# A change to a kernel

A Trainium2 kernel in raw Bass. Each change is traced through the code before it is run; then its result is given, and at the end why.

## The inputs

The reference program's inputs, by name, type and shape:

~~~text
x: float32 [2048, 512]
adj: float32 [2048, 2048]
L0_gnn_adj_scaling_factor: float32 []
L0_gnn_weight: float32 [512, 512]
L0_gnn_wgt_alpha: float32 []
L0_gnn_act_alpha: float32 []
L0_gnn_act_alpha2: float32 []
L1_gnn_W1: float32 [512, 64]
L1_gnn_W2: float32 [64, 64]
L1_gnn_W3: float32 [512, 64]
L1_gnn_U1_0: float32 [512, 512]
L1_gnn_U1_1: float32 [512, 512]
L1_gnn_U2_0: float32 [512, 512]
L1_gnn_U2_1: float32 [512, 512]
L1_gnn_gamma: float32 [512]
L1_gnn_beta: float32 [512]
~~~

## The kernel

This version passes the check below. Parts that the changes do not touch are left out, as marked.

~~~python
import numpy as np
import concourse.bass as bass
from concourse import mybir
from contextlib import ExitStack
F32, F16, I32 = mybir.dt.float32, mybir.dt.float16, mybir.dt.int32
ALU, ACT, AX = mybir.AluOpType, mybir.ActivationFunctionType, mybir.AxisListType
P = 128
N, D, DA = 2048, 512, 64
T = N // P
KC = D // P
G = 4
NG = T // G
CH = 512
NC = N // CH
ROUND = 12582912.0
EPS = 1e-5
SX, SW, SA, SV = 2.0 ** 10, 2.0 ** 8, 2.0 ** 10, 2.0 ** 8
LOG_SE = 13 * float(np.log(2.0))
E_TOP = 8200.0
TOP_P = 0.9
Z_P, PHI_P = 1.2816, 0.1755
SEARCH = (7, 6)
E_LOW = 0.25
BISECT = 42
NEVER = 0
AIM = ((3.0, 3.0), (4.0, 3.0, 3.0))
OVERSHOOT = 0.15
OPEN = 1
R_GROUPS = 3
R_BEHIND = 2
R_FIRST = T - R_GROUPS * (G // 2) - R_BEHIND
R_HI = 2 + 2 * T
R_ALL = R_HI + T
R_CUTS = (0, 4, 18, 25, 29, 43, R_ALL)
class Chain:
    def __init__(self, eng, sem, base=0):
        self.eng, self.sem, self.base, self.n = eng, sem, base, 0
    def __call__(self, ins, behind=0):
        self.n += 1
        ins.then_inc(self.sem, 1)
        self.eng.wait_ge(self.sem, self.base + self.n - behind)
    def free(self, ins):
        self.n += 1
        ins.then_inc(self.sem, 1)
def build(nc, x, adjT, scal, w, W1T, W2, W3, U10, U11, U20, U21, gamma, beta, out):
    ctx = ExitStack()
    with ctx:
        def sb(name, shape, dt):
            return ctx.enter_context(nc.sbuf_tensor(name, shape, dt))
        def bank(name):
            return ctx.enter_context(nc.psum_tensor(name, [P, CH], F32))
        def sem(name):
            return ctx.enter_context(nc.semaphore(name))
        def dram(name, shape, dt):
            return nc.dram_tensor(name, shape, dt, kind="Internal").ap()
# ... lines 56 to 63 left out
        XR = sb("XR", [P, T, 2, D], F16)
        VR = sb("VR", [P, T, 2, D], F16)
        x_all = XR[:, :, :, :].rearrange("p t h d -> p t (h d)").bitcast(F32)
        E = sb("E", [P, 2 * G, N], F32)
# ... lines 68 to 70 left out
        EC = sb("EC", [P, 2, 2, CH], F16)
        ET = sb("ET", [P, 2, T, P], F16)
        AT = sb("AT", [P, 2, T, P], F16)
        WS = sb("WS", [P, N], F32)
        UW = sb("UW", [P, KC, 2, D], F16)
        WPK = sb("WPK", [P, KC, 2, 2, P], F16)
        gam = sb("gam", [P, D], F32)
        bet = sb("bet", [P, D], F32)
        XF = sb("XF", [P, D], F32)
        XHL = sb("XHL", [P, 2, D], F16)
        XT = sb("XT", [P, 2, KC, P], F16)
        PKf = sb("PKf", [P, 2 * P], F32)
        UO = sb("UO", [P, D], F32)
        RT = sb("RT", [P, D], F32)
        VHL = sb("VHL", [P, 2, D], F16)
        AD = sb("AD", [P, D], F32)
        ident = sb("ident", [P, P], F16)
# ... lines 88 to 90 left out
        sc = sb("sc", [P, 32], F32)
        mv = sb("mv", [P, T, 2], F32)
        st6 = sb("st6", [P, 4, 6], F32)
        rstd = sb("rstd", [P, T], F32)
# ... lines 95 to 110 left out
        fq = sb("fq", [P, 4], F32)
        frs = rstd
        ZT = Khl[:, 0, 0:2 * D].bitcast(F32)
        fin_y = [E[:, 2 * h, :].rearrange("p (t d) -> p t d", t=G) for h in range(2)]
        fin_x = [E[:, 2 * h + 1, :].rearrange("p (t d) -> p t d", t=G) for h in range(2)]
        mean_w = PKf[:, 0:P]
        sup = E[:, 0:2, :].rearrange("p a n -> p (a n)").bitcast(F16).rearrange("p (t d) -> p t d", t=T)
        U10p = E[:, 2, :].bitcast(F16).rearrange("p (k h d) -> p k h d", k=KC, h=2)
        U11p = E[:, 3, :].bitcast(F16).rearrange("p (k h d) -> p k h d", k=KC, h=2)
        raw = E[:, 4:6, :]
        misc = E[:, 6, :].rearrange("p (a d) -> p a d", a=4)
        X1T, tmp = misc[:, 0, :], misc[:, 1, :]
        xq = misc[:, 2, 0:D // 2].bitcast(F16)
        wq = E[:, 7, 0:N // 2].bitcast(F16).rearrange("p (k d) -> p k d", k=KC)
        w1t = E[0:DA, 7, N // 2:N // 2 + D]
        w2s = E[0:DA, 7, N // 2 + D:N // 2 + D + DA]
        w3s = misc[:, 3, 0:KC * DA].rearrange("p (k d) -> p k d", k=KC)
        w_raw = ET[:, :, :, :].rearrange("p h t c -> p (h t c)").bitcast(F32).rearrange("p (k d) -> p k d", k=KC)
        u_raw = WS[:, :].rearrange("p (k d) -> p k d", k=KC)
        u_parts = (U10p, U11p, UW, AT[:, :, :, :].rearrange("p h t c -> p (h t c)")
                   .rearrange("p (k h d) -> p k h d", k=KC, h=2))
        LB = [bank("LB0"), bank("LB1")]
        TB = [bank("TB0"), bank("TB1")]
        AB, RB, XB, UB = bank("AB"), bank("RB"), bank("XB"), bank("UB")
        xb16 = XB[:, :].bitcast(F16)
        (s_const, s_ident, s_scal, s_win, s_uin, s_wsmall, s_gb, s_xin, s_vmean, s_wstat, s_wvar, s_lnvar, s_quantw, s_wscale,
         s_uscaled, s_upart_h, s_upart_l, s_u21out, s_lnpow, s_xq, s_xqT, s_xqTc, s_mm1, s_sup, s_w12, s_wpk) = [sem(n) for n in (
            "s_const", "s_ident", "s_scal", "s_win", "s_uin", "s_wsmall", "s_gb", "s_xin", "s_vmean", "s_wstat", "s_wvar", "s_lnvar",
            "s_quantw", "s_wscale", "s_uscaled", "s_upart_h", "s_upart_l", "s_u21out", "s_lnpow", "s_xq", "s_xqT", "s_xqTc",
            "s_mm1", "s_sup", "s_w12", "s_wpk")]
        s_raw, s_ah, s_al, s_mm2, s_atout, s_x1, s_x1out, s_var, s_pow = [sem(n) for n in (
            "s_raw", "s_ah", "s_al", "s_mm2", "s_atout", "s_x1", "s_x1out", "s_var", "s_pow")]
        s_xf, s_xh, s_xl, s_xout, s_xT, s_xTc, s_u, s_ue, s_uout, s_v, s_ve, s_vh, s_vl, s_vout, \
            s_pk, s_pkc, s_pklo = [sem(n) for n in (
                "s_xf", "s_xh", "s_xl", "s_xout", "s_xT", "s_xTc", "s_u", "s_ue", "s_uout",
                "s_v", "s_ve", "s_vh", "s_vl", "s_vout", "s_pk", "s_pkc", "s_pklo")]
        s_lf, s_lc, s_sq, s_max, s_exp, s_gvar, s_gsig, s_lnu, s_u0, s_any, s_kept = [
            sem(n) for n in ("s_lf", "s_lc", "s_sq", "s_max", "s_exp", "s_gvar", "s_gsig", "s_lnu",
                             "s_u0", "s_any", "s_kept")]
        s_eh, s_el, s_ecfree, s_tf, s_tfree, s_et, s_a = [sem(n) for n in (
            "s_eh", "s_el", "s_ecfree", "s_tf", "s_tfree", "s_et", "s_a")]
        s_atinh, s_atinl, s_rh, s_adin, s_r, s_re, s_rsum, s_rout, s_xr, s_vr, s_u21in = [sem(n) for n in (
            "s_atinh", "s_atinl", "s_rh", "s_adin", "s_r", "s_re", "s_rsum", "s_rout", "s_xr", "s_vr", "s_u21in")]
        s_zin, s_y, s_yout, s_fvar, s_frs, s_res, s_out = [sem(n) for n in (
            "s_zin", "s_y", "s_yout", "s_fvar", "s_frs", "s_res", "s_out")]
        s_finx, s_finy = ([sem(f"{n}{h}") for h in range(2)] for n in ("s_finx", "s_finy"))
        c_dve, c_act, c_pool = sem("c_dve"), sem("c_act"), sem("c_pool")
        opened = [s_a, s_et, s_lc, s_sq, s_mm1, s_y, s_yout, s_pkc, s_pklo, s_re, s_rout, s_sup,
                  s_tf, s_ue, s_uout, s_ve, s_vl, s_vout, s_x1out, s_xl, s_xqT, s_xqTc]
        block = ctx.enter_context(nc.Block())
        def weights_src(u):
            return u.rearrange("(k p) d -> p k d", p=P)
        def step_order(s, logits, terms, r_tiles, pairs, r_behind):
            logits(s, 0)
            terms(s, 0)
            logits(s, 1)
            r_tiles(s)
            for g in range(NG):
                if g + 1 < NG:
                    terms(s, g + 1)
                if 1 <= g <= R_BEHIND:
                    r_behind(s, r_of(g, 0) - 1)
                pairs(s, g)
        def r_of(g, p):
            return R_FIRST + g * (G // 2) + min(g, R_BEHIND) + p if g < R_GROUPS else None
        def nothing(s, g):
            pass
        @block.sync
        def _(sp):
            sp.dma_start(w_raw, weights_src(w)).then_inc(s_win, 16)
            sp.dma_start(sc[:, 0:4], scal.partition_broadcast(P)).then_inc(s_scal, 16)
            sp.dma_start(x_all, x.rearrange("(t p) d -> p t d", p=P)).then_inc(s_xin, 16)
            sp.dma_start(w1t, W1T).then_inc(s_wsmall, 16)
            sp.dma_start(w2s, W2).then_inc(s_wsmall, 16)
            sp.dma_start(w3s, W3.rearrange("(k p) d -> p k d", p=P)).then_inc(s_wsmall, 16)
            sp.dma_start(raw[:, 0, :], adjT[0]).then_inc(s_raw, 16)
            sp.dma_start(gam[:, :], gamma.partition_broadcast(P)).then_inc(s_gb, 16)
            sp.dma_start(bet[:, :], beta.partition_broadcast(P)).then_inc(s_gb, 16)
            for n, u in enumerate((U10, U11, U20, U21)):
                sp.wait_ge(s_upart_h, n)
                sp.wait_ge(s_upart_l, n)
                sp.dma_start(u_raw, weights_src(u)).then_inc(s_uin, 16)
            sp.wait_ge(s_upart_h, 4)
            sp.wait_ge(s_upart_l, 4)
            sp.dma_start(u21_d, u_parts[3]).then_inc(s_u21out, 16)
            def l0_stores(t):
                sp.wait_ge(s_x1, t + 1)
                sp.dma_start(x1_d[t], X1T).then_inc(s_x1out, 16)
            def x_store(n, t):
                sp.wait_ge(s_xl, n + 1 + OPEN)
                sp.dma_start(x_parts[t], XHL[:, :, :]).then_inc(s_xout, 16)
            def post0_stores(t):
                x_store(t, t)
                sp.wait_ge(s_ue, t + 1 + OPEN)
                sp.dma_start(xu10_d[t], UO[:, :]).then_inc(s_uout, 16)
                sp.wait_ge(s_vl, t + 1 + OPEN)
                sp.dma_start(v_parts[t], VHL[:, :, :]).then_inc(s_vout, 16)
            def adj_in(t):
                sp.wait_ge(s_raw, 16 * t)
                sp.wait_ge(s_ah, t - 1)
                sp.wait_ge(s_al, t - 1)
                sp.dma_start(raw[:, t % 2, :], adjT[t]).then_inc(s_raw, 16)
            def at_out(t):
                sp.wait_ge(s_ah, t + 1)
                sp.wait_ge(s_al, t + 1)
                sp.dma_start(adj_parts[t], AT[:, :, :, :].rearrange("p h t c -> p h (t c)")).then_inc(s_atout, 16)
# ... lines 217 to 228 left out
            def at_hi_in(s, t):
                sp.wait_ge(s_rh, t + s * T)
                sp.dma_start(AT[:, 0, :, :].rearrange("p t c -> p (t c)"), adj_parts[t, :, 0]).then_inc(s_atinh, 16)
            def at_lo_in(s, t):
                sp.wait_ge(s_r, t + s * T)
                sp.dma_start(AT[:, 1, :, :].rearrange("p t c -> p (t c)"), adj_parts[t, :, 1]).then_inc(s_atinl, 16)
            def ad_in(s, t):
                sp.wait_ge(s_rsum, t + s * T)
                sp.dma_start(AD[:, :], (z0_d if s else xu10_d)[t]).then_inc(s_adin, 16)
            def r_store(s, t):
                if s == 0:
                    sp.wait_ge(s_vl, t + T + 1 + OPEN)
                    sp.dma_start(v_parts[t], VHL[:, :, :]).then_inc(s_vout, 16)
                else:
                    sp.wait_ge(s_rsum, t + T + 1)
                    sp.dma_start(z1_d[t], RT[:, :]).then_inc(s_rout, 16)
            def r_tiles(s):
                at_hi_in(s, 0)
                at_lo_in(s, 0)
                ad_in(s, 0)
                with sp.Fori(1, R_FIRST + 1) as t:
                    at_hi_in(s, t)
                    at_lo_in(s, t)
                    ad_in(s, t)
                    r_store(s, t - 1)
            def z_in(t):
                sp.wait_ge(s_y, t + OPEN)
                sp.wait_ge(s_rout, 16 * t + 16 + OPEN)
                sp.dma_start(ZT, z1_d[t]).then_inc(s_zin, 16)
            def y_store(t):
                sp.wait_ge(s_y, t + 1 + OPEN)
                sp.dma_start(z1_d[t], UO[:, :]).then_inc(s_yout, 16)
            def z0_store(t):
                sp.wait_ge(s_ue, t + T + 1 + OPEN)
                sp.dma_start(z0_d[t], UO[:, :]).then_inc(s_uout, 16)
            def fin_in(b, y=True, x=True):
                if b >= 2:
                    sp.wait_ge(s_out, 16 * (b - 1))
                rows = slice(G * b, G * b + G)
                if x:
                    sp.dma_start(fin_x[b % 2], x1_d[rows].rearrange("t p d -> p t d")).then_inc(s_finx[b % 2], 16)
                if y:
                    sp.wait_ge(s_yout, 16 * G * (b + 1) + OPEN)
                    sp.dma_start(fin_y[b % 2], z1_d[rows].rearrange("t p d -> p t d")).then_inc(s_finy[b % 2], 16)
            def fin_out(b):
                sp.wait_ge(s_res, b + 1)
                sp.dma_start(out[G * b:G * b + G].rearrange("t p d -> p t d"), fin_y[b % 2]).then_inc(s_out, 16)
# ... lines 276 to 305 left out
            def r_behind(s, r):
                at_hi_in(s, r + 1)
                at_lo_in(s, r + 1)
                ad_in(s, r + 1)
                r_store(s, r)
# ... lines 311 to 334 left out
        def _(pool):
# ... lines 336 to 355 left out
            for n in range(4):
                pool.wait_ge(s_upart_h, n + 1)
                q.tensor_tensor(u_parts[n][:, :, 1, :], u_raw, u_parts[n][:, :, 0, :],
                                ALU.subtract).then_inc(s_upart_l, 1)
            def x_lo(n):
                pool.wait_ge(s_xf, n + 1)
                pool.wait_ge(s_xh, n + 1)
                q.tensor_tensor(XHL[:, 1, :], XF[:, :], XHL[:, 0, :], ALU.subtract).then_inc(s_xl, 1)
            def pk_lo(n, s, t, before, count):
                i = bass.ts(t, P)
                pool.wait_ge(s_pkc, n + 1 + OPEN)
                pool.wait_ge(before, count + OPEN)
                q.tensor_tensor(Plz[0:DA, i], PKf[0:DA, 0:P], Phh[0:DA, i], ALU.subtract).then_inc(s_pklo, 1)
                pool.wait_ge(s_pklo, 2 * n + 1 + OPEN)
                q.tensor_tensor(Khl[DA:P, s, i], PKf[DA:P, P:2 * P], Khl[DA:P, s, i], ALU.subtract).then_inc(s_pklo, 1)
                pool.wait_ge(s_pklo, 2 * n + 2 + OPEN)
            def v_lo(m):
                pool.wait_ge(s_vh, m + 1)
                q.tensor_tensor(VHL[:, 1, :], RT[:, :], VHL[:, 0, :], ALU.subtract).then_inc(s_vl, 1)
            def l0(t):
                pool.wait_ge(s_var, t + 1)
                q.tensor_tensor(sc[:, 14:15], sc[:, 13:14], powc[:, 0, 0:1], ALU.pow).then_inc(s_pow, 1)
            l0(0)
            x_lo(0)
# ... lines 380 to 386 left out
            def terms(s, g):
                pool.wait_ge(s_gvar, s * NG + g + 1)
                q.tensor_tensor(g4[:, 3, :], g4[:, 2, :], powc[:, 1, 0:G], ALU.pow).then_inc(s_gsig, 1)
            def r_sum(s, t):
                r = t + s * T
                pool.wait_ge(s_adin, 16 * r + 16)
                pool.wait_ge(s_re, r + 1 + OPEN)
                q.tensor_tensor(RT[:, :], RT[:, :], AD[:, :], ALU.add).then_inc(s_rsum, 1)
                if s == 0:
                    v_lo(T + r)
            def r_tiles(s):
                with pool.Fori(0, R_FIRST) as t:
                    r_sum(s, t)
            def e_lo(s, t, c):
                qq = t + s * T
                pool.wait_ge(s_eh, NC * qq + c + 1)
                q.tensor_tensor(EC[:, c % 2, 1, :], E[:, t % (2 * G), c * CH:(c + 1) * CH],
                                EC[:, c % 2, 0, :], ALU.subtract).then_inc(s_el, 1)
            def tile(s, g, i):
                t = g * G + i
# ... lines 407 to 426 left out
                else:
                    pool.wait_ge(s_zin, 16 * t + 16)
                    pool.wait_ge(s_ue, n + 1 + OPEN)
                    q.tensor_tensor(UO[:, :], UO[:, :], ZT, ALU.add).then_inc(s_y, 1)
                    if g == NG - 1:
                        pool.wait_ge(s_fvar, i + 1)
                        b = slice(i * G, i * G + G)
                        q.tensor_tensor(frs[:, b], frs[:, b], powc[:, 0, 0:G], ALU.pow).then_inc(s_frs, 1)
            def pairs(s, g):
                for i in range(G):
                    tile(s, g, i)
            step_order(0, nothing, terms, r_tiles, pairs, r_sum)
            step_order(1, nothing, terms, r_tiles, pairs, r_sum)
        @block.tensor
        def _(pe):
            mm, tr = nc.tensor.matmul, nc.tensor.transpose
            pe.wait_ge(s_ident, 6)
            pe.wait_ge(s_const, 5)
            pe.wait_ge(s_vmean, 1)
            mm(LB[0][:, 0:2], mean_w[:, :], sc[:, 5:7], start=True, stop=True).then_inc(s_wstat, 1)
            pe.wait_ge(s_wsmall, 48)
            for k in range(KC):
                i = mm(LB[1][:, k * DA:(k + 1) * DA], w1t[:, k * P:(k + 1) * P], w2s, start=True, stop=True)
            i.then_inc(s_w12, 1)
            pe.wait_ge(s_quantw, 1)
            with pe.Fori(0, T) as t:
                pe.wait_ge(s_xq, t + 1)
                pe.wait_ge(s_xqTc, t + OPEN)
                for k in range(KC):
                    i = tr(xb16[:, k * P:(k + 1) * P], xq[:, k * P:(k + 1) * P], ident[:, :])
                i.then_inc(s_xqT, 1)
                pe.wait_ge(s_xqTc, t + 1 + OPEN)
                pe.wait_ge(s_sup, t + OPEN)
                for k in range(KC):
                    i = mm(AB[:, :], XT[:, 0, k, :], wq[:, k, :], start=(k == 0), stop=(k == KC - 1))
                i.then_inc(s_mm1, 1)
            def adj_product_hi(t):
                pe.wait_ge(s_ah, t + 1)
                pe.wait_ge(s_x1, t)
                for j in range(T):
                    mm(AB[:, :], AT[:, 0, j, :], sup[:, j, :], start=(j == 0), stop=False)
                    mm(LB[0][:, 0:1], AT[:, 0, j, :], ones16[:, :], start=(j == 0), stop=False)
            def adj_product_lo(t):
                pe.wait_ge(s_al, t + 1)
                for j in range(T):
                    mm(AB[:, :], AT[:, 1, j, :], sup[:, j, :], start=False, stop=(j == T - 1))
                    i = mm(LB[0][:, 0:1], AT[:, 1, j, :], ones16[:, :], start=False, stop=(j == T - 1))
                i.then_inc(s_mm2, 1)
            def three(dst, hi, lo, whi, wlo, first=True, last=True):
                n = 0
                for a, b in ((hi, whi), (lo, whi), (hi, wlo)):
                    for k in range(KC):
                        i = mm(dst, a(k), b(k), start=(first and n == 0), stop=(last and n == 3 * KC - 1))
                        n += 1
                return i
            xh, xl = (lambda k: XT[:, 0, k, :]), (lambda k: XT[:, 1, k, :])
            def x_transposed(n):
                pe.wait_ge(s_xh, n + 1)
                pe.wait_ge(s_xl, n + 1 + OPEN)
                for h in range(2):
                    for k in range(KC):
                        i = tr(xb16[:, (h * KC + k) * P:(h * KC + k + 1) * P], XHL[:, h, k * P:(k + 1) * P], ident[:, :])
                i.then_inc(s_xT, 1)
            def pk_product(n):
                for w in range(2):
                    i = three(XB[:, w * P:(w + 1) * P], lambda k: WPK[:, k, w, 0, :], lambda k: WPK[:, k, w, 1, :], xh, xl)
                i.then_inc(s_pk, 1)
            def post0(n):
                pe.wait_ge(s_xTc, n + 1)
                pe.wait_ge(s_ue, n + OPEN)
                three(UB[:, :], xh, xl, lambda k: U10p[:, k, 0, :], lambda k: U10p[:, k, 1, :]).then_inc(s_u, 1)
                pe.wait_ge(s_ve, n + OPEN)
                three(RB[:, :], xh, xl, lambda k: U11p[:, k, 0, :], lambda k: U11p[:, k, 1, :]).then_inc(s_v, 1)
                pk_product(n)
            pe.wait_ge(s_upart_h, 3)
            pe.wait_ge(s_upart_l, 3)
            pe.wait_ge(s_wpk, 8)
            pe.wait_ge(s_sup, T + OPEN)
            adj_product_hi(0)
            adj_product_lo(0)
            with pe.Fori(1, T) as t:
                adj_product_hi(t)
                pe.wait_ge(s_pkc, t - 1 + OPEN)
                x_transposed(t - 1)
                adj_product_lo(t)
                post0(t - 1)
            pe.wait_ge(s_pkc, T - 1 + OPEN)
            x_transposed(T - 1)
            post0(T - 1)
            def logits_chunk(s, gq, t, c):
                m = NC * (t + s * T) + c
                if gq:
                    pe.wait_ge(s_lc, m - 1 + OPEN)
                elif c >= 2:
                    pe.wait_ge(s_lc, NC * t + c - 1 + OPEN)
                else:
                    pe.wait_ge(s_lc, NC * t + OPEN)
                keys = Khl[:, s, c * CH:(c + 1) * CH]
                mm(LB[c % 2][:, :], Phh[:, bass.ts(t, P)], keys, start=True, stop=False)
                mm(LB[c % 2][:, :], Plz[:, bass.ts(t, P)], keys, start=False, stop=True).then_inc(s_lf, 1)
            def logits(s, g):
                pe.wait_ge(s_pklo, 2 * T * (s + 1) + OPEN)
                if s + g == 0:
                    pe.wait_ge(s_x1, T)
                with pe.Fori(g * G, g * G + G) as t:
                    for c in range(NC):
                        logits_chunk(s, s * NG + g, t, c)
            def r_products(s, t, a, b):
# ... lines 535 to 537 left out
                for k in range(a, b):
                    if k == 0:
                        pe.wait_ge(s_atinh, 16 * r + 16)
                        pe.wait_ge(s_re, r + OPEN)
                    if k == R_HI:
                        pe.wait_ge(s_atinl, 16 * r + 16)
# ... lines 544 to 554 left out
            def r_tiles(s):
                pe.wait_ge(s_vr, 16 * (s + 1))
                with pe.Fori(0, R_FIRST) as t:
                    r_products(s, t, 0, R_ALL)
            def terms_transposed(s, g, qq, c):
                m = NC * qq + c
                pe.wait_ge(s_eh, m + 1)
                if s or g or c >= 2:
                    pe.wait_ge(s_et, m - 1 + OPEN)
                else:
                    pe.wait_ge(s_et, NC * qq + OPEN)
                pe.wait_ge(s_el, m + 1)
                for h in range(2):
# ... lines 568 to 571 left out
            def terms_product(s, g, t):
                qq = t + s * T
                pe.wait_ge(s_xf, qq + T)
                for c in range(NC):
                    if g + 2 < NG and c % 2 == 0:
                        for lc in (c, c + 1):
                            logits_chunk(s, s * NG + g + 2, t + 2 * G, lc)
                    pe.wait_ge(s_et, NC * qq + c + 1 + OPEN)
                    for b in range(CH // P):
                        j = c * (CH // P) + b
                        for x_, y_ in ((0, 0), (0, 1), (1, 0)):
                            i = mm(AB[:, :], ET[:, x_, j, :], XR[:, j, y_, :], start=(j == 0 and x_ == y_ == 0),
                                   stop=(j == T - 1 and x_ == 1))
                i.then_inc(s_a, 1)
            def tile(s, g, i):
                t = g * G + i
# ... lines 588 to 602 left out
                if s == 0:
                    pe.wait_ge(s_pkc, n + OPEN)
                x_transposed(n)
                r_products(s, r, cuts[2], cuts[3])
# ... lines 607 to 615 left out
            def pairs(s, g):
                pe.wait_ge(s_xr, 16 * (s + 1))
                if s:
                    pe.wait_ge(s_u21in, 16)
                for i in range(G):
                    tile(s, g, i)
            def r_behind(s, t):
                r_products(s, t, 0, R_ALL)
            step_order(0, logits, nothing, r_tiles, pairs, r_behind)
            step_order(1, logits, nothing, r_tiles, pairs, r_behind)
        @block.scalar
        def _(act):
            a = nc.scalar.activation
            for n in range(4):
                act.wait_ge(s_uin, 16 * (n + 1))
                a(u_raw, u_raw, ACT.Copy, scale=SW).then_inc(s_uscaled, 1)
                act.wait_ge(s_uscaled, n + 1)
                a(u_parts[n][:, :, 0, :], u_raw, ACT.Copy).then_inc(s_upart_h, 1)
                with act.Fori(n * T // 4, (n + 1) * T // 4) as t:
                    act.wait_ge(s_xqT, t + 1 + OPEN)
                    act.wait_ge(s_mm1, t + OPEN)
                    a(XT[:, 0, :, :].rearrange("p k c -> p (k c)"), xb16[:, 0:D], ACT.Copy).then_inc(s_xqTc, 1)
            def adj_hi(t):
                act.wait_ge(s_raw, 16 * t + 16)
                act.wait_ge(s_mm2, t)
                act.wait_ge(s_atout, 16 * t)
                a(AT[:, 0, :, :].rearrange("p t c -> p (t c)"), raw[:, t % 2, :], ACT.Copy, scale=SA).then_inc(s_ah, 1)
            def x_hi(n, stored):
                act.wait_ge(s_xf, n + 1)
                act.wait_ge(s_xT, n)
                act.wait_ge(s_xout, 16 * stored)
                a(XHL[:, 0, :], XF[:, :], ACT.Copy).then_inc(s_xh, 1)
            def x_transposed(n):
                act.wait_ge(s_xT, n + 1)
                a(XT[:, :, :, :].rearrange("p h k c -> p (h k c)"), xb16, ACT.Copy).then_inc(s_xTc, 1)
            def pk(n, s, t):
                act.wait_ge(s_pk, n + 1)
                act.wait_ge(s_pklo, 2 * n + OPEN)
                a(PKf[:, :], XB[:, 0:2 * P], ACT.Copy, scale=SV / (SX * SW)).then_inc(c_act, 1)
                a(Phh[:, bass.ts(t, P)], XB[:, 0:P], ACT.Copy, scale=SV / (SX * SW)).then_inc(c_act, 1)
                a(Khl[:, s, bass.ts(t, P)], XB[:, P:2 * P], ACT.Copy, scale=SV / (SX * SW)).then_inc(s_pkc, 1)
            def v_hi(m, stored):
                act.wait_ge(s_vout, 16 * stored + OPEN)
                a(VHL[:, 0, :], RT[:, :], ACT.Copy).then_inc(s_vh, 1)
            def post0(t):
                act.wait_ge(s_u, t + 1)
                act.wait_ge(s_uout, 16 * t + OPEN)
                a(UO[:, :], UB[:, :], ACT.Copy, scale=SV / (SX * SW)).then_inc(s_ue, 1)
                act.wait_ge(s_v, t + 1)
                act.wait_ge(s_vl, t + OPEN)
                a(RT[:, :], RB[:, :], ACT.Copy, scale=SV / (SX * SW)).then_inc(s_ve, 1)
                act.wait_ge(s_ve, t + 1 + OPEN)
                v_hi(t, t)
                pk(t, 0, t)
            act.wait_ge(s_u21out, 16)
            adj_hi(0)
            act.wait_ge(s_mm2, 1)
# ... lines 673 to 684 left out
            def logits_out(qq, slot):
                for c in range(NC):
                    act.wait_ge(s_lf, NC * qq + c + 1)
                    a(E[:, slot, c * CH:(c + 1) * CH], LB[c % 2][:, :], ACT.Copy, scale=1.0 / (SV * SV),
                      accum_out=ls[:, bass.ds(slot, 1), c:c + 1].rearrange("p a b -> p (a b)")).then_inc(s_lc, 1)
            def squared(qq, slot):
                act.wait_ge(s_lc, NC * qq + NC + OPEN)
                for h in range(2):
                    act.wait_ge(s_sq, 2 * qq + h + OPEN)
                    a(squares[:, :], E[:, slot, h * N // 2:(h + 1) * N // 2], ACT.Square,
                      accum_out=lq[:, bass.ds(slot, 1), h]).then_inc(s_sq, 1)
            def logits(s, g):
                gq = s * NG + g
                if gq == 1:
                    act.wait_ge(s_x1out, 16 * T + OPEN)
                for t in range(G):
                    if gq >= 2:
                        act.wait_ge(s_el, NC * (gq * G + t - 2 * G + 1))
                    logits_out(gq * G + t, (gq % 2) * G + t)
                for t in range(G):
                    squared(gq * G + t, (gq % 2) * G + t)
            def terms(s, g):
                gq = s * NG + g
                for t in range(G):
                    qq, slot = gq * G + t, (gq % 2) * G + t
                    act.wait_ge(s_sq, 2 * qq + 2 + OPEN)
                    act.wait_ge(s_max, qq + 1)
                    a(E[:, slot, :], E[:, slot, :], ACT.Exp, bias=nmx[:, slot:slot + 1],
                      accum_out=tot[:, slot:slot + 1]).then_inc(s_exp, 1)
                    if t == G - 2:
                        act.wait_ge(s_lnu, gq + 1)
                        a(u0[:, :], g4[:, 10, :], ACT.Exp).then_inc(s_u0, 1)
            def r_out(s, t):
                r = t + s * T
                act.wait_ge(s_r, r + 1)
                if s == 0:
                    act.wait_ge(s_vl, r + T + OPEN)
                else:
                    act.wait_ge(s_vl, 2 * T + OPEN)
                    act.wait_ge(s_rout, 16 * t + OPEN)
                a(RT[:, :], RB[:, :], ACT.Copy, scale=rinv[:, bass.ds(t, 1)]).then_inc(s_re, 1)
                if s == 0:
                    act.wait_ge(s_rsum, r + 1)
                    v_hi(r + T, r + T)
            def r_tiles(s):
                with act.Fori(0, R_FIRST) as t:
                    r_out(s, t)
            def split(s, g, t, c):
                qq = t + s * T
                act.wait_ge(s_kept, qq + 1)
                if qq or c >= 2:
                    act.wait_ge(s_tf, NC * qq + c - 1 + OPEN)
                a(EC[:, c % 2, 0, :], E[:, t % (2 * G), c * CH:(c + 1) * CH], ACT.Copy).then_inc(s_eh, 1)
            def collect(s, t, c):
                qq = t + s * T
                act.wait_ge(s_tf, NC * qq + c + 1 + OPEN)
                act.wait_ge(s_a, qq + OPEN)
                b = CH // P
                a(ET[:, :, c * b:(c + 1) * b, :],
                  TB[c % 2][:, :].bitcast(F16).rearrange("p (h b c) -> p h b c", h=2, b=b),
                  ACT.Copy).then_inc(s_et, 1)
            def tile(s, g, i):
                t = g * G + i
# ... lines 748 to 764 left out
                if g + 2 < NG:
                    squared(qq + 2 * G, slot)
                act.wait_ge(s_a, qq + 1 + OPEN)
                act.wait_ge(s_xl, n + OPEN)
                act.wait_ge(s_kept, qq + 1)
                a(XF[:, :], AB[:, :], ACT.Copy, scale=rden[:, slot:slot + 1]).then_inc(s_xf, 1)
                act.wait_ge(s_xf, n + 1)
                act.wait_ge(s_xT, n)
                act.wait_ge(s_xout, 16 * (n if s == 0 else 2 * T))
                a(XHL[:, 0, :], XF[:, :], ACT.Copy).then_inc(s_xh, 1)
                if more:
                    collect(s, t + 1, 0)
# ... lines 777 to 787 left out
                else:
                    act.wait_ge(s_uout, 32 * T + OPEN)
                    act.wait_ge(s_yout, 16 * t + OPEN)
                a(UO[:, :], UB[:, :], ACT.Copy, scale=SV / (SX * SW)).then_inc(s_ue, 1)
                if s == 0:
                    pk(n, 1, t)
            def pairs(s, g):
                for i in range(G):
                    tile(s, g, i)
# ... lines 797 to 799 left out
        def _(dve):
            v = nc.vector
            ch = Chain(dve, c_dve)
            dve.wait_ge(s_win, 16)
            for k in range(KC):
                i = v.bn_stats(st6[:, k, :], w_raw[:, k, :])
# ... lines 806 to 808 left out
            ch(v.tensor_tensor(sc[:, 6:7], sc[:, 6:7], sc[:, 17:18], ALU.add))
            dve.wait_ge(s_scal, 16)
            v.tensor_copy(sc[:, 5:6], sc[:, 16:17]).then_inc(s_vmean, 1)
            dve.wait_ge(s_wstat, 1)
            NW = D * D
            ch(v.tensor_copy(sc[:, 7:9], LB[0][:, 0:2]))
            ch(v.tensor_tensor(sc[:, 9:10], sc[:, 7:8], sc[:, 7:8], ALU.mult))
            ch(v.tensor_tensor(sc[:, 9:10], sc[:, 8:9], sc[:, 9:10], ALU.subtract))
            v.tensor_scalar(sc[:, 10:11], sc[:, 9:10], NW / (NW - 1.0), None, ALU.mult).then_inc(s_wvar, 1)
            ch(v.reciprocal(sc[:, 18:22], sc[:, 0:4]))
            ch(v.tensor_scalar(sc[:, 22:23], sc[:, 2:3], 1.0 / 15, None, ALU.mult))
            ch(v.tensor_scalar(sc[:, 23:24], sc[:, 1:2], 1.0 / 7, None, ALU.mult))
            ch(v.tensor_scalar(sc[:, 24:25], sc[:, 3:4], 1.0 / (15 * SA), sc[:, 0:1], ALU.mult, ALU.mult))
            ch(v.tensor_tensor(sc[:, 24:25], sc[:, 24:25], sc[:, 18:19], ALU.mult))
            dve.wait_ge(s_xin, 16)
            for t in range(T):
                ch(v.bn_stats(st6[:, t % 4, :], x_all[:, t, :]))
                ch(v.bn_aggr(mv[:, t, :], st6[:, t % 4, :]))
            v.tensor_scalar(rstd[:, :], mv[:, :, 1], EPS, None, ALU.add).then_inc(s_lnvar, 1)
            dve.wait_ge(s_wscale, 1)
            ch(v.tensor_scalar(w_raw, w_raw, sc[:, 7:8], sc[:, 11:12], ALU.subtract, ALU.mult))
            ch(v.tensor_scalar(w_raw, w_raw, sc[:, 19:20], 1.0, ALU.mult, ALU.min))
            ch(v.tensor_scalar(w_raw, w_raw, -1.0, 7.0, ALU.max, ALU.mult))
            ch(v.tensor_scalar(w_raw, w_raw, ROUND, ROUND, ALU.add, ALU.subtract))
            v.tensor_copy(wq, w_raw).then_inc(s_quantw, 1)
            dve.wait_ge(s_w12, 1)
            ch(v.tensor_scalar(AD[:, 0:KC * DA], LB[1][:, 0:KC * DA], SW, None, ALU.mult))
            ch(v.tensor_scalar(AD[:, KC * DA:2 * KC * DA], w3s.rearrange("p k d -> p (k d)"), SW, None, ALU.mult))
            for wi in range(2):
                src = AD[:, wi * KC * DA:(wi + 1) * KC * DA].rearrange("p (k c) -> p k c", k=KC)
                for half in range(2):
                    c = slice(half * DA, (half + 1) * DA)
                    v.tensor_copy(WPK[:, :, wi, 0, c], src).then_inc(s_wpk, 1)
                    dve.wait_ge(s_wpk, 4 * wi + 2 * half + 1)
                    v.tensor_tensor(WPK[:, :, wi, 1, c], src, WPK[:, :, wi, 0, c], ALU.subtract).then_inc(s_wpk, 1)
            ch(v.memset(flag[:, :], 0.0))
            dve.wait_ge(s_lnpow, 1)
            base, per = ch.n, 6
            def quantise_x(t, ct):
                ct(v.tensor_scalar(tmp, x_all[:, t, :], mv[:, t, 0:1], rstd[:, bass.ds(t, 1)], ALU.subtract, ALU.mult))
                ct(v.tensor_scalar(tmp, tmp, 0.0, sc[:, 20:21], ALU.max, ALU.mult))
                ct(v.tensor_scalar(tmp, tmp, 1.0, 15.0, ALU.min, ALU.mult))
                dve.wait_ge(s_xqT, t + OPEN)
                v.tensor_scalar(xq, tmp, ROUND, ROUND, ALU.add, ALU.subtract).then_inc(s_xq, 1)
            def quantise_support(t, ct):
                dve.wait_ge(s_mm1, t + 1 + OPEN)
                ct(v.tensor_scalar(X1T, AB[:, :], sc[:, 22:23], sc[:, 23:24], ALU.mult, ALU.mult))
                ct(v.tensor_scalar(X1T, X1T, 0.0, sc[:, 21:22], ALU.max, ALU.mult))
                ct(v.tensor_scalar(X1T, X1T, 1.0, 15.0, ALU.min, ALU.mult))
                v.tensor_scalar(sup[:, t, :], X1T, ROUND, ROUND, ALU.add, ALU.subtract).then_inc(s_sup, 1)
            quantise_x(0, Chain(dve, c_dve, base))
            with dve.Fori(0, T - 1) as t:
                ct = Chain(dve, c_dve, t * per + base + per // 2)
                dve.wait_ge(s_xq, t + 1)
                quantise_x(t + 1, ct)
                quantise_support(t, ct)
                assert ct.n == per
            quantise_support(T - 1, Chain(dve, c_dve, base + per * (T - 1) + per // 2))
            base += per * T
            def adj_lo(t):
                dve.wait_ge(s_ah, t + 1)
                v.scalar_tensor_tensor(AT[:, 1, :, :].rearrange("p t c -> p (t c)"), raw[:, t % 2, :], SA,
                                       AT[:, 0, :, :].rearrange("p t c -> p (t c)"), ALU.mult,
                                       ALU.subtract).then_inc(s_al, 1)
            per0 = 7
            def layer0(t):
                ct = Chain(dve, c_dve, t * per0 + base)
                adj_lo(t)
                dve.wait_ge(s_mm2, t + 1)
                dve.wait_ge(s_x1out, 16 * t + OPEN)
                ct(v.tensor_scalar(sc[:, 25:26], LB[0][:, 0:1], 1.0 / SA, 1.0, ALU.mult, ALU.add))
                ct(v.tensor_scalar(sc[:, 25:26], sc[:, 25:26], 1e-12, SA, ALU.max, ALU.mult))
                v.scalar_tensor_tensor(X1T, AB[:, :], sc[:, 24:25], x_all[:, t, :], ALU.mult, ALU.add).then_inc(s_x1, 1)
                dve.wait_ge(s_x1, t + 1)
                ct(v.bn_stats(st6[:, 0, :], X1T))
                ct.free(v.reciprocal(rinv[:, bass.ds(t, 1)], sc[:, 25:26]))
                ct(v.bn_aggr(mv[:, 0, :], st6[:, 0, :]))
                v.tensor_scalar(sc[:, 13:14], mv[:, 0, 1:2], EPS, None, ALU.add).then_inc(s_var, 1)
                dve.wait_ge(s_pow, t + 1)
                dve.wait_ge(s_xl, t + OPEN)
                ct(v.tensor_scalar(tmp, X1T, mv[:, 0, 0:1], sc[:, 14:15], ALU.subtract, ALU.mult))
                v.tensor_scalar(XF[:, :], tmp, 0.0, SX, ALU.max, ALU.mult).then_inc(s_xf, 1)
                assert ct.n == per0 - 1
            with dve.Fori(0, T) as t:
                layer0(t)
                v.tensor_copy(sc[:, 26:27], sc[:, 25:26]).then_inc(c_dve, 1)
            base += per0 * T
            MEAN, MSQ, VAR, SIG, LO, FLO, HI, FHI, U, F_, LNU, TGT, A1, A2, A3, A4, THR, NXT, BAD, DEN, C0 = range(21)
            def row(k):
                return g4[:, k, :]
            def pair(k):
                return g4[:, k:k + 2, :]
            junk = [WS[:, :].bitcast(mybir.dt.bfloat16)[:, h * N:(h + 1) * N] for h in range(2)]
            def s_of(e, t, k, op):
                return v.scalar_tensor_tensor(junk[t % 2], e, g4[:, k, t:t + 1], e, op, ALU.mult,
                                              accum_out=g4[:, F_, t:t + 1])
            def both(k):
                return g4[:, k:k + 1, :].broadcast_to([P, 2, G])
# ... lines 907 to 955 left out
            def slots_of(g):
                first = (g % 2) * G
                return [(first + t, t) for t in range(G)], bass.ds(first, G)
            def first_guess(g, gq, ct):
                tiles, sl = slots_of(g)
                for slot, t in tiles:
                    dve.wait_ge(s_lc, NC * G * gq + NC * (t + 1) + OPEN)
                    ct(v.tensor_reduce(row(A2)[:, t:t + 1], E[:, slot, :], AX.X, ALU.max))
                    v.tensor_scalar(nmx[:, bass.ds(slot, 1)], row(A2)[:, t:t + 1], -1.0, LOG_SE, ALU.mult,
# ... lines 965 to 1067 left out
            for s in range(2):
                SEARCH_N, aim = SEARCH[s], AIM[s]
                GUESS_C, GROUP_C = 13, 45 + 17 * SEARCH_N
# ... lines 1071 to 1087 left out
            def wide(u):
                return u[:, :].unsqueeze(1).broadcast_to([P, G, D])
# ... lines 1090 to 1108 left out
_INS = ["x", "adjT", "scal", "w", "W1T", "W2", "W3", "U10", "U11", "U20", "U21", "gamma", "beta"]
def kernel(x, adj, L0_gnn_adj_scaling_factor, L0_gnn_weight, L0_gnn_wgt_alpha, L0_gnn_act_alpha, L0_gnn_act_alpha2,
# ... lines 1111 to 1124 left out
    args = [nc.dram_tensor(k, arrays[k].shape, _mybir.dt.float32, kind="ExternalInput").ap() for k in _INS]
    out = nc.dram_tensor("out", (T, P, D), _mybir.dt.float32, kind="ExternalOutput").ap()
# ... lines 1127 to 1130 left out
~~~

## The check

Each version is built for the chip and then run in the instruction-level simulator with its race detector on. The run must end, and the outputs must be finite and agree with the reference within bounds. A version can fail by a data race, a semaphore race, a deadlock, NaN or inf, wrong values, a read of memory that it has not written, or a refusal by the build. The simulator fills memory that was never written with NaN and refuses most reads of bytes that still belong to an earlier tile.

## Change 1, to the kernel above

~~~diff
--- before.py
+++ after.py
@@ -120,7 +120,8 @@
         raw = E[:, 4:6, :]
         misc = E[:, 6, :].rearrange("p (a d) -> p a d", a=4)
         X1T, tmp = misc[:, 0, :], misc[:, 1, :]
-        xq = misc[:, 2, 0:D // 2].bitcast(F16)
+        to_round = VR[:, :, :, :].rearrange("p t h d -> p t (h d)").bitcast(F32)
+        xq = [ET[:, h, :, :].rearrange("p t c -> p (t c)").rearrange("p (t d) -> p t d", t=G) for h in range(2)]
         wq = E[:, 7, 0:N // 2].bitcast(F16).rearrange("p (k d) -> p k d", k=KC)
         w1t = E[0:DA, 7, N // 2:N // 2 + D]
         w2s = E[0:DA, 7, N // 2 + D:N // 2 + D + DA]
@@ -133,11 +134,11 @@
         TB = [bank("TB0"), bank("TB1")]
         AB, RB, XB, UB = bank("AB"), bank("RB"), bank("XB"), bank("UB")
         xb16 = XB[:, :].bitcast(F16)
-        (s_const, s_ident, s_scal, s_win, s_uin, s_wsmall, s_gb, s_xin, s_vmean, s_wstat, s_wvar, s_lnvar, s_quantw, s_wscale,
-         s_uscaled, s_upart_h, s_upart_l, s_u21out, s_lnpow, s_xq, s_xqT, s_xqTc, s_mm1, s_sup, s_w12, s_wpk) = [sem(n) for n in (
-            "s_const", "s_ident", "s_scal", "s_win", "s_uin", "s_wsmall", "s_gb", "s_xin", "s_vmean", "s_wstat", "s_wvar", "s_lnvar",
+        (s_const, s_ident, s_scal, s_win, s_uin, s_wsmall, s_gb, s_vmean, s_wstat, s_wvar, s_lnvar, s_quantw, s_wscale,
+         s_uscaled, s_upart_h, s_upart_l, s_u21out, s_lnpow, s_xq, s_xqT, s_xqTc, s_mm1, s_mm1r, s_sup, s_w12, s_wpk) = [sem(n) for n in (
+            "s_const", "s_ident", "s_scal", "s_win", "s_uin", "s_wsmall", "s_gb", "s_vmean", "s_wstat", "s_wvar", "s_lnvar",
             "s_quantw", "s_wscale", "s_uscaled", "s_upart_h", "s_upart_l", "s_u21out", "s_lnpow", "s_xq", "s_xqT", "s_xqTc",
-            "s_mm1", "s_sup", "s_w12", "s_wpk")]
+            "s_mm1", "s_mm1r", "s_sup", "s_w12", "s_wpk")]
         s_raw, s_ah, s_al, s_mm2, s_atout, s_x1, s_x1out, s_var, s_pow = [sem(n) for n in (
             "s_raw", "s_ah", "s_al", "s_mm2", "s_atout", "s_x1", "s_x1out", "s_var", "s_pow")]
         s_xf, s_xh, s_xl, s_xout, s_xT, s_xTc, s_u, s_ue, s_uout, s_v, s_ve, s_vh, s_vl, s_vout, \
@@ -154,8 +155,9 @@
         s_zin, s_y, s_yout, s_fvar, s_frs, s_res, s_out = [sem(n) for n in (
             "s_zin", "s_y", "s_yout", "s_fvar", "s_frs", "s_res", "s_out")]
         s_finx, s_finy = ([sem(f"{n}{h}") for h in range(2)] for n in ("s_finx", "s_finy"))
+        s_xin = [sem(f"s_xin{b}") for b in range(NG)]
         c_dve, c_act, c_pool = sem("c_dve"), sem("c_act"), sem("c_pool")
-        opened = [s_a, s_et, s_lc, s_sq, s_mm1, s_y, s_yout, s_pkc, s_pklo, s_re, s_rout, s_sup,
+        opened = [s_a, s_et, s_lc, s_sq, s_mm1, s_mm1r, s_y, s_yout, s_pkc, s_pklo, s_re, s_rout,
                   s_tf, s_ue, s_uout, s_ve, s_vl, s_vout, s_x1out, s_xl, s_xqT, s_xqTc]
         block = ctx.enter_context(nc.Block())
         def weights_src(u):
@@ -179,7 +181,9 @@
         def _(sp):
             sp.dma_start(w_raw, weights_src(w)).then_inc(s_win, 16)
             sp.dma_start(sc[:, 0:4], scal.partition_broadcast(P)).then_inc(s_scal, 16)
-            sp.dma_start(x_all, x.rearrange("(t p) d -> p t d", p=P)).then_inc(s_xin, 16)
+            for b in range(NG):
+                sp.dma_start(x_all[:, G * b:G * b + G, :], x[G * P * b:G * P * (b + 1)].rearrange("(t p) d -> p t d", p=P)
+                             ).then_inc(s_xin[b], 16)
             sp.dma_start(w1t, W1T).then_inc(s_wsmall, 16)
             sp.dma_start(w2s, W2).then_inc(s_wsmall, 16)
             sp.dma_start(w3s, W3.rearrange("(k p) d -> p k d", p=P)).then_inc(s_wsmall, 16)
@@ -449,17 +453,27 @@
                 i = mm(LB[1][:, k * DA:(k + 1) * DA], w1t[:, k * P:(k + 1) * P], w2s, start=True, stop=True)
             i.then_inc(s_w12, 1)
             pe.wait_ge(s_quantw, 1)
-            with pe.Fori(0, T) as t:
-                pe.wait_ge(s_xq, t + 1)
-                pe.wait_ge(s_xqTc, t + OPEN)
+            banks = (AB, RB)
+            def xq_transposed(b, i):
+                t = b * G + i
+                pe.wait_ge(s_xq, b + 1)
+                pe.wait_ge(s_xqTc, max(t - 1, 0) + OPEN)
                 for k in range(KC):
-                    i = tr(xb16[:, k * P:(k + 1) * P], xq[:, k * P:(k + 1) * P], ident[:, :])
-                i.then_inc(s_xqT, 1)
+                    ins = tr(TB[i % 2][:, :].bitcast(F16)[:, k * P:(k + 1) * P], xq[b % 2][:, i, k * P:(k + 1) * P], ident[:, :])
+                ins.then_inc(s_xqT, 1)
+            def xq_product(b, i):
+                t = b * G + i
                 pe.wait_ge(s_xqTc, t + 1 + OPEN)
-                pe.wait_ge(s_sup, t + OPEN)
+                pe.wait_ge(s_mm1r, max(t - 1, 0) + OPEN)
                 for k in range(KC):
-                    i = mm(AB[:, :], XT[:, 0, k, :], wq[:, k, :], start=(k == 0), stop=(k == KC - 1))
-                i.then_inc(s_mm1, 1)
+                    ins = mm(banks[i % 2][:, :], XT[:, i % 2, k, :], wq[:, k, :], start=(k == 0), stop=(k == KC - 1))
+                ins.then_inc(s_mm1, 1)
+            for b in range(NG):
+                xq_transposed(b, 0)
+                for i in range(1, G):
+                    xq_transposed(b, i)
+                    xq_product(b, i - 1)
+                xq_product(b, G - 1)
             def adj_product_hi(t):
                 pe.wait_ge(s_ah, t + 1)
                 pe.wait_ge(s_x1, t)
@@ -501,7 +515,7 @@
             pe.wait_ge(s_upart_h, 3)
             pe.wait_ge(s_upart_l, 3)
             pe.wait_ge(s_wpk, 8)
-            pe.wait_ge(s_sup, T + OPEN)
+            pe.wait_ge(s_sup, NG)
             adj_product_hi(0)
             adj_product_lo(0)
             with pe.Fori(1, T) as t:
@@ -631,10 +645,12 @@
                 a(u_raw, u_raw, ACT.Copy, scale=SW).then_inc(s_uscaled, 1)
                 act.wait_ge(s_uscaled, n + 1)
                 a(u_parts[n][:, :, 0, :], u_raw, ACT.Copy).then_inc(s_upart_h, 1)
-                with act.Fori(n * T // 4, (n + 1) * T // 4) as t:
+                for i in range(G):
+                    t = n * G + i
                     act.wait_ge(s_xqT, t + 1 + OPEN)
-                    act.wait_ge(s_mm1, t + OPEN)
-                    a(XT[:, 0, :, :].rearrange("p k c -> p (k c)"), xb16[:, 0:D], ACT.Copy).then_inc(s_xqTc, 1)
+                    act.wait_ge(s_mm1, max(t - 1, 0) + OPEN)
+                    a(XT[:, i % 2, :, :].rearrange("p k c -> p (k c)"),
+                      TB[i % 2][:, :].bitcast(F16)[:, 0:D], ACT.Copy).then_inc(s_xqTc, 1)
             def adj_hi(t):
                 act.wait_ge(s_raw, 16 * t + 16)
                 act.wait_ge(s_mm2, t)
@@ -820,17 +836,19 @@
             ch(v.tensor_scalar(sc[:, 23:24], sc[:, 1:2], 1.0 / 7, None, ALU.mult))
             ch(v.tensor_scalar(sc[:, 24:25], sc[:, 3:4], 1.0 / (15 * SA), sc[:, 0:1], ALU.mult, ALU.mult))
             ch(v.tensor_tensor(sc[:, 24:25], sc[:, 24:25], sc[:, 18:19], ALU.mult))
-            dve.wait_ge(s_xin, 16)
-            for t in range(T):
-                ch(v.bn_stats(st6[:, t % 4, :], x_all[:, t, :]))
-                ch(v.bn_aggr(mv[:, t, :], st6[:, t % 4, :]))
-            v.tensor_scalar(rstd[:, :], mv[:, :, 1], EPS, None, ALU.add).then_inc(s_lnvar, 1)
             dve.wait_ge(s_wscale, 1)
             ch(v.tensor_scalar(w_raw, w_raw, sc[:, 7:8], sc[:, 11:12], ALU.subtract, ALU.mult))
             ch(v.tensor_scalar(w_raw, w_raw, sc[:, 19:20], 1.0, ALU.mult, ALU.min))
             ch(v.tensor_scalar(w_raw, w_raw, -1.0, 7.0, ALU.max, ALU.mult))
             ch(v.tensor_scalar(w_raw, w_raw, ROUND, ROUND, ALU.add, ALU.subtract))
             v.tensor_copy(wq, w_raw).then_inc(s_quantw, 1)
+            for b in range(NG):
+                dve.wait_ge(s_xin[b], 16)
+                for i in range(G):
+                    (ch if i == G - 1 else ch.free)(v.bn_stats(st6[:, i, :], x_all[:, G * b + i, :]))
+                for i in range(G):
+                    (ch if i == G - 1 else ch.free)(v.bn_aggr(mv[:, G * b + i, :], st6[:, i, :]))
+            v.tensor_scalar(rstd[:, :], mv[:, :, 1], EPS, None, ALU.add).then_inc(s_lnvar, 1)
             dve.wait_ge(s_w12, 1)
             ch(v.tensor_scalar(AD[:, 0:KC * DA], LB[1][:, 0:KC * DA], SW, None, ALU.mult))
             ch(v.tensor_scalar(AD[:, KC * DA:2 * KC * DA], w3s.rearrange("p k d -> p (k d)"), SW, None, ALU.mult))
@@ -843,28 +861,39 @@
                     v.tensor_tensor(WPK[:, :, wi, 1, c], src, WPK[:, :, wi, 0, c], ALU.subtract).then_inc(s_wpk, 1)
             ch(v.memset(flag[:, :], 0.0))
             dve.wait_ge(s_lnpow, 1)
-            base, per = ch.n, 6
-            def quantise_x(t, ct):
-                ct(v.tensor_scalar(tmp, x_all[:, t, :], mv[:, t, 0:1], rstd[:, bass.ds(t, 1)], ALU.subtract, ALU.mult))
-                ct(v.tensor_scalar(tmp, tmp, 0.0, sc[:, 20:21], ALU.max, ALU.mult))
-                ct(v.tensor_scalar(tmp, tmp, 1.0, 15.0, ALU.min, ALU.mult))
-                dve.wait_ge(s_xqT, t + OPEN)
-                v.tensor_scalar(xq, tmp, ROUND, ROUND, ALU.add, ALU.subtract).then_inc(s_xq, 1)
-            def quantise_support(t, ct):
-                dve.wait_ge(s_mm1, t + 1 + OPEN)
-                ct(v.tensor_scalar(X1T, AB[:, :], sc[:, 22:23], sc[:, 23:24], ALU.mult, ALU.mult))
-                ct(v.tensor_scalar(X1T, X1T, 0.0, sc[:, 21:22], ALU.max, ALU.mult))
-                ct(v.tensor_scalar(X1T, X1T, 1.0, 15.0, ALU.min, ALU.mult))
-                v.tensor_scalar(sup[:, t, :], X1T, ROUND, ROUND, ALU.add, ALU.subtract).then_inc(s_sup, 1)
-            quantise_x(0, Chain(dve, c_dve, base))
-            with dve.Fori(0, T - 1) as t:
-                ct = Chain(dve, c_dve, t * per + base + per // 2)
-                dve.wait_ge(s_xq, t + 1)
-                quantise_x(t + 1, ct)
-                quantise_support(t, ct)
-                assert ct.n == per
-            quantise_support(T - 1, Chain(dve, c_dve, base + per * (T - 1) + per // 2))
-            base += per * T
+            def quantise_x(b):
+                tiles = slice(G * b, G * b + G)
+                for i in range(G):
+                    t = G * b + i
+                    (ch if i == G - 1 else ch.free)(v.tensor_scalar(
+                        to_round[:, t, :], x_all[:, t, :], mv[:, t, 0:1], rstd[:, t:t + 1], ALU.subtract, ALU.mult))
+                u = to_round[:, tiles, :]
+                ch(v.tensor_scalar(u, u, 0.0, sc[:, 20:21], ALU.max, ALU.mult))
+                ch(v.tensor_scalar(u, u, 1.0, 15.0, ALU.min, ALU.mult))
+                if b >= 2:
+                    dve.wait_ge(s_xqT, G * (b - 1) + OPEN)
+                else:
+                    dve.wait_ge(s_quantw, 1)
+                v.tensor_scalar(xq[b % 2], u, ROUND, ROUND, ALU.add, ALU.subtract).then_inc(s_xq, 1)
+            def quantise_support(b):
+                tiles = slice(G * b, G * b + G)
+                dve.wait_ge(s_xq, b + 1)
+                for i in range(G):
+                    t = G * b + i
+                    dve.wait_ge(s_mm1, t + 1 + OPEN)
+                    v.tensor_scalar(to_round[:, t, :], (AB, RB)[i % 2][:, :], sc[:, 22:23], sc[:, 23:24], ALU.mult,
+                                    ALU.mult).then_inc(s_mm1r, 1)
+                dve.wait_ge(s_mm1r, G * (b + 1) + OPEN)
+                u = to_round[:, tiles, :]
+                ch(v.tensor_scalar(u, u, 0.0, sc[:, 21:22], ALU.max, ALU.mult))
+                ch(v.tensor_scalar(u, u, 1.0, 15.0, ALU.min, ALU.mult))
+                v.tensor_scalar(sup[:, tiles, :], u, ROUND, ROUND, ALU.add, ALU.subtract).then_inc(s_sup, 1)
+            quantise_x(0)
+            for b in range(1, NG):
+                quantise_x(b)
+                quantise_support(b - 1)
+            quantise_support(NG - 1)
+            base = ch.n
             def adj_lo(t):
                 dve.wait_ge(s_ah, t + 1)
                 v.scalar_tensor_tensor(AT[:, 1, :, :].rearrange("p t c -> p (t c)"), raw[:, t % 2, :], SA,
~~~

### Trace

1. The hunks, in order.
- Names: `to_round` views VR as F32 [P, 16, 512]. `xq` becomes two F16 views [P, 4, 512] of ET, formerly a piece of `misc`.
- Semaphores: `s_mm1r` is new and opened, `s_sup` is no longer opened, and `s_xin` becomes four semaphores.
- Sync: x arrives in four DMAs of four tiles each.
- Tensor: transposes go to TB[0/1] instead of XB, products alternate AB/RB, and the loops are unrolled. The later wait becomes `s_sup` >= NG.
- Scalar: copies TB[i % 2] to XT[:, i % 2].
- Vector: weight quantisation moves ahead of the x statistics, which are batched by four. Both quantisers are batched in `to_round`, and `base = ch.n`.

2. Sizes of the views. VR holds 16*2*512 halves = 32 KiB per partition, which is 16*512 floats, so `to_round` fits exactly. One half of ET is 16*128 = 2048 halves = 4*512, so `xq[h]` fits. No tensor is added.

3. Does the input split cover x? Batch b reads rows 512b to 512b+511 into tiles 4b to 4b+3, so b = 3 ends at 2047 and tile 15. Each DMA has its own semaphore and `dve.wait_ge(s_xin[b], 16)` takes the full count. The Trainium skill's DMA page warns that two DMAs in flight on one semaphore can fill each other's count; here none share.

4. Does `xq` overwrite live weights? `w_raw` is the whole of ET, last read by `v.tensor_copy(wq, w_raw).then_inc(s_quantw, 1)`. For b = 0 and 1, `dve.wait_ge(s_quantw, 1)` precedes the write. For b = 2 the wait is s_xqT >= 4+1, meaning four transposes of batch 0 from `xq[0]` plus the opening. For b = 3 it is 9, batch 1 done. Closed by those waits.

5. Moved weight block. It reads sc 7, 11 and 19. Column 19 comes from the chained reciprocal still above it, and column 11 is guarded by `dve.wait_ge(s_wscale, 1)`. That wait now precedes the increment of s_lnvar. Could the producer of s_wscale demand s_lnvar first? That would be a deadlock. The producer is in left-out lines (336 to 355 open the Pool block). On the printed side s_wvar is still incremented before the wait, so a producer needing only s_wvar proceeds. This stays an open risk without printed evidence for it.

6. Statistics. For b = 0, three `bn_stats` are freed and the fourth goes through `ch`, whose wait covers every counted increment, so all four st6 rows are complete. The `bn_aggr` group ends the same way, so batch 1 may rewrite st6. After b = 3, rstd reads a complete mv. s_lnpow still guards the use of rstd.

7. `quantise_x(0)`: four writes to tiles 0 to 3, the last waiting for all, then two chained in-place ops on [P, 4, 512], exactly overlapping input and output. The last op writes `xq[0]` and increments s_xq to 1. `quantise_x(1)` touches tiles 4 to 7. Then `quantise_support(0)` rewrites tiles 0 to 3: is the earlier reader finished? `dve.wait_ge(s_xq, b + 1)` waits for 1, that very read. For b = 3 it waits for 4.

8. Transposes on the tensor engine, with opening 1. t = 0 and t = 1 wait for s_xqTc >= 1. t = 2 reuses TB[0] and waits for 2, so copy 0 is done. t = 7 waits for 7, copies 0 to 5, and TB[1] was last read by copy 5. t = 15 waits for 15, copies 0 to 13. G is even, so i % 2 equals t % 2. Four 128-column F16 runs are aligned and of even length, which agrees with the word rule of the PSUM page. The scalar engine's concurrent read is of the other bank.

9. XT and the copies. Copy t waits s_xqT >= t+2, so transpose t is done, and s_mm1 >= max(t-1,0)+1. Copy 2 needs one product, number 0, which read XT[:, 0]. Copy 15 needs 14 products, with product 13 the last reader of half 1. Product t waits s_xqTc >= t+2, copy t. Both directions hold.

10. Product banks. t = 2 writes AB again and waits s_mm1r >= 2, meaning the vector read of product 0. t = 3 needs 3, reads 0 and 1. t = 15 needs 15, reads 0 to 13. The vector reads tile t after s_mm1 >= t+2, from `(AB, RB)[i % 2]`, the same parity. Each tensor_scalar has one PSUM tensor input, legal by the PSUM page.

11. Can these wait in a ring? PE order is T0, T1, P0, T2, P1, T3, P2, P3, T4. P2 needs vector read 0, which comes in `quantise_support(0)` after `quantise_x(1)`. That call waits only for its own chain and s_quantw. T4 needs s_xq >= 2, already issued before support 0. `quantise_x(2)` follows the four reads of support 0, so its five on s_xqT are already due. Batch 2's T8 needs s_xq = 3, given next. The scalar's u work for n needs DMAs gated by s_upart_h and s_upart_l of n. No ring in the printed lines.

12. Support rounding. Four increments bring s_mm1r to 5 for b = 0 and 17 for b = 3, and `dve.wait_ge(s_mm1r, G * (b + 1) + OPEN)` requires all. `sup[:, tiles, :]` then increments s_sup, one per batch. The adjacency wait is s_sup >= 4 with no opening; since `opened` dropped it, 4 can only mean all batches. The opened list keeps 22 entries.

13. Later users of the borrowed memory. RB is next written in `post0(0)`, after the s_sup wait covering all its reads. TB is rewritten after product 15 waited for s_xqTc 17. ET is next written by `collect`; the scalar engine itself waited s_xqT 17. The load of VR is in left-out lines but its data, `v_parts`, is stored after s_vl, which descends from s_sup. The second XT half is rewritten after a later s_xT, behind all products on PE.

14. Chain base. Former `base` was ch.n plus 6*T; all new steps go through `ch` or `ch.free`, so `base = ch.n` equals the c_dve count. s_xq, s_mm1r and s_sup increments are not on c_dve. layer0 starts from the correct number. It writes `X1T`, `tmp` and mv[:, 0] in order behind waits that finished the quantiser.

15. Weighing: every printed reuse closes. The riskiest new access is the reuse of VR tiles by the support over the x values, closed by `dve.wait_ge(s_xq, b + 1)`. What remains is the unseen producer of s_wscale, which could turn the moved block into a deadlock, and unseen early users of ET or VR. The forecast is a pass.

Verdict before the run: it passes the check (chance of passing: 82 in 100).

### Result

The version passed the check.

## Why change 1 passed

A near version failed with a data race:

~~~text
PsumBankConflict: PSUM bank conflict (core 0): Activation READ(XB) and the earlier PE WRITE(XB) both use PSUM bank 6, partitions 0-31, and nothing orders them: the earlier instruction is PE instruction #13 and engine Activation is only synchronized with PE instructions through #9.
Prior Instruction I-1308 :  PE Matmult out=[dt.float16@XB_set+896:[[1024, 128], [1, 128]]] in=[dt.float16@ident_set:[[128, 128], [1, 128]], dt.float16@ET_set+896:[[4096, 128], [1, 128]]] start_tensor_calc=True stop_tensor_calc=True is_transpose=True tile_size=(128, 128) tile_position=(0, 0)  update:S[s_xqT]++1
[cut]
~~~

From that version to this one:

~~~diff
--- before.py
+++ after.py
@@ -458,13 +458,12 @@
                 t = b * G + i
                 pe.wait_ge(s_xq, b + 1)
-                pe.wait_ge(s_xqTc, t - 1 + OPEN if i else t + OPEN)
+                pe.wait_ge(s_xqTc, max(t - 1, 0) + OPEN)
                 for k in range(KC):
-                    j = (i % 2) * KC + k
-                    ins = tr(xb16[:, j * P:(j + 1) * P], xq[b % 2][:, i, k * P:(k + 1) * P], ident[:, :])
+                    ins = tr(TB[i % 2][:, :].bitcast(F16)[:, k * P:(k + 1) * P], xq[b % 2][:, i, k * P:(k + 1) * P], ident[:, :])
                 ins.then_inc(s_xqT, 1)
             def xq_product(b, i):
                 t = b * G + i
                 pe.wait_ge(s_xqTc, t + 1 + OPEN)
-                pe.wait_ge(s_mm1r, t - 1 + OPEN if i else t + OPEN)
+                pe.wait_ge(s_mm1r, max(t - 1, 0) + OPEN)
                 for k in range(KC):
                     ins = mm(banks[i % 2][:, :], XT[:, i % 2, k, :], wq[:, k, :], start=(k == 0), stop=(k == KC - 1))
@@ -652,5 +651,5 @@
                     act.wait_ge(s_mm1, max(t - 1, 0) + OPEN)
                     a(XT[:, i % 2, :, :].rearrange("p k c -> p (k c)"),
-                      xb16[:, (i % 2) * D:(i % 2 + 1) * D], ACT.Copy).then_inc(s_xqTc, 1)
+                      TB[i % 2][:, :].bitcast(F16)[:, 0:D], ACT.Copy).then_inc(s_xqTc, 1)
             def adj_hi(t):
                 act.wait_ge(s_raw, 16 * t + 16)
~~~

The riskiest place is the overlap of transposes with copies. `max(t - 1, 0) + OPEN` lets the transpose of tile t start when copies 0 to t-2 are done, so it may run while Activation copies tile t-1. What keeps this legal is `TB[i % 2]`: neighbouring tiles use different banks, and tile t's bank was last read by copy t-2, which that wait covers.

The near version had nearly the same wait but put both tiles in `xb16`, halves of the one bank XB. The message gives the write as `XB_set+896` from `ET_set+896`: j = 7, so i = 1, k = 3, the last transpose of tile 1. PE instructions up to #9 are one `mean_w` product, four `w2s` products and the four transposes of tile 0; #13 is therefore the end of tile 1. Activation, synchronized only through #9, is likely the copy of tile 0, reading the other half. Disjoint columns do not help.

The deciding rule is in the PSUM skill page and the message: two engines must not touch one bank and 32-partition quadrant unordered. Before the change, `pe.wait_ge(s_xqTc, t + OPEN)` held each transpose until the previous copy ended. The altered `s_mm1r` wait is not what the message concerns. On a chip: not run.

The trace in hindsight. The forecast was right. Step 8 decided it: "The scalar engine's concurrent read is of the other bank", with t = 2 waiting for 2 and t = 15 for 15, which recount correctly. Steps 9 and 10 close XT and AB/RB by the same parity, also recounted. Step 15 called the VR reuse the riskiest access, although the near failure lay in the bank reuse that step 8 closed. Step 5 rested on the left-out producer of s_wscale, and step 13 partly on left-out lines for VR and ET; the pass settles both doubts for the simulator.

To carry over. When a change lets TensorE fill the next tile while another engine still reads the last one, check that the two tiles lie in different PSUM banks, not merely in different columns of one bank.
